# A change to a kernel

A Trainium2 kernel in Tile for eight cores. Each change is traced through the code before it is run; then its result is given, and at the end why.

## The inputs

From the reference program:

~~~python
kernel_name = 'mk_adj_resnorm_d1_adj_r2_a13a8f'
_drawn_inputs = setup_float32
def setup_float32(seed: int=0):
    np.random.seed(seed)
    _w = jnp.asarray
    def _rec_inputs():
        import jax
        import jax.numpy as jnp
        _gk = jax.random.key(0)
        x = -0.0001538 + 1 * jax.random.normal(jax.random.fold_in(_gk, 1), (128, 128, 384), jnp.float32)
        _a = jax.random.bernoulli(jax.random.fold_in(_gk, 2), 0.0625, (128, 128, 128))
        _a = jnp.logical_or(_a, jnp.swapaxes(_a, -1, -2))
        _a = jnp.logical_or(_a, jnp.eye(128, dtype=bool))
        _af = _a.astype(jnp.float32)
        _af = _af * jax.random.uniform(jax.random.fold_in(_gk, 3), (128, 128, 128), jnp.float32, 0.05, 4.42607)
        adj = _af
        return (x, adj)
    x, adj = _rec_inputs()
    def _L0_gnn_setup():
        import jax, jax.numpy as jnp
        import numpy as np
        NUM_HEADS = 12
        HIDDEN = 384
        HEAD = HIDDEN // NUM_HEADS
        SCALE = HIDDEN ** (-0.5)
        key = jax.random.key(0)
        ks = jax.random.split(key, 8)
        B, N = (16, 256)
        std = HIDDEN ** (-0.5)
        return {'x': jax.random.normal(ks[0], (B, N, HIDDEN), dtype=jnp.float32), 'encoding_bias': jax.random.normal(ks[1], (B, N, N), dtype=jnp.float32), 'Wq': jax.random.normal(ks[2], (HIDDEN, HIDDEN), dtype=jnp.float32) * std, 'Wk': jax.random.normal(ks[3], (HIDDEN, HIDDEN), dtype=jnp.float32) * std, 'Wv': jax.random.normal(ks[4], (HIDDEN, HIDDEN), dtype=jnp.float32) * std, 'bv': jax.random.normal(ks[5], (HIDDEN,), dtype=jnp.float32) * 0.01, 'Wo': jax.random.normal(ks[6], (HIDDEN, HIDDEN), dtype=jnp.float32) * std, 'bo': jax.random.normal(ks[7], (HIDDEN,), dtype=jnp.float32) * 0.01}
    _L0_gnn_all = _L0_gnn_setup()
    _L0_gnn_in = {k: v for k, v in _L0_gnn_all.items() if k in ('Wq', 'Wk', 'Wv', 'bv', 'Wo', 'bo')}
    del _L0_gnn_all
    return {'x': x, 'adj': adj, 'L0_gnn_Wq': _L0_gnn_in['Wq'], 'L0_gnn_Wk': _L0_gnn_in['Wk'], 'L0_gnn_Wv': _L0_gnn_in['Wv'], 'L0_gnn_bv': _L0_gnn_in['bv'], 'L0_gnn_Wo': _L0_gnn_in['Wo'], 'L0_gnn_bo': _L0_gnn_in['bo']}
def setup_float32(seed=0):
    import zlib
    import numpy as np
    out = dict(_drawn_inputs(seed))
    spreads = {}
    factors = {'L0_gnn_bv': 5.273, 'L0_gnn_bo': 5.82}
    for name, (base, spread) in spreads.items():
        noise = np.random.default_rng([zlib.crc32(name.encode()), seed]).standard_normal(out[name].shape)
        drawn = base * np.exp(spread * noise) if base else spread * noise
        out[name] = jnp.asarray(drawn.astype(out[name].dtype))
    for name, factor in factors.items():
        out[name] = (out[name] * factor).astype(out[name].dtype)
    return out
def setup_inputs():
    return {k: jnp.asarray(v).astype(jnp.bfloat16) for k, v in setup_float32(0).items()}
~~~

## The kernel

This version passes the check below.

~~~python
from contextlib import ExitStack
from concourse import bass, mybir
from concourse.libnrt import (
    PhysicalAddress,
    get_dma_mask_from_physical,
    logical_to_physical_core_id,
)
from concourse.masks import make_identity
BF = mybir.dt.bfloat16
F32 = mybir.dt.float32
ACT = mybir.ActivationFunctionType
ALU = mybir.AluOpType
ENG = mybir.EngineType
NB = 16
GROUPS = (1, 2, 4, 4, 4, 1)
BUFS = 3
GMAX = max(GROUPS)
NG = len(GROUPS)
START = [sum(GROUPS[:g]) for g in range(NG)]
WHERE = [(g, i) for g in range(NG) for i in range(GROUPS[g])]
H = 12
D = 32
C = 384
N = 128
SCALE = C ** (-0.5)
EPS = 1e-5
CHUNKS = [(1, 0, 128)] * 15 + [(1, 0, 64), (0, 64, 128)]
ARMS = 256
WARM = 22
def input_shard_spec():
    return {}
def _send_plan(arm):
    node = arm.node_id_4 if hasattr(arm, "node_id_4") else arm.pa.node_id
    first = arm.logical - arm.logical % 8
    rank = arm.logical % 8
    src = arm.pa.phys
    dst = logical_to_physical_core_id(first, node & 1, trn_type="TRN2")
    return rank, PhysicalAddress.from_phys(dst), get_dma_mask_from_physical(src % 128, dst)
PRIO = dict(
    xt=-2.69, xe=-3.05, ea=-5.49, qk=-1.75, qe=5.17, pv=0.77,
    ve=5.01, S=-3.12, exp=5.46, P=0.87, PV=-3.88, on=-1.27,
    pt=1.5, ot=1.91, po=-1.9, y=-7.51, sq=12.92, rs=-10.21,
    ln=1.92, xc=-0.72,
)
SPREAD = 1.55
def _prio(key):
    c = key[0]
    if c not in PRIO:
        return {"q": -12.0, "k": -11.0, "v": -3.0, "o": -1.5}.get(key[1] if len(key) > 1 else "", -1.0)
    if c in ("xt", "xe", "ea", "qk", "qe", "pv", "ve"):
        g = key[1]
        if g == 0:
            return -10 + 0.1 * PRIO[c]
        n = GROUPS[g]
        if c in ("xt", "xe", "ea"):
            i = 0.4 * key[2] / n
        elif c in ("qk", "qe"):
            i = 0.4 + 0.4 * ((3 if key[2] == "k" else 0) + key[3]) / 6
        else:
            i = 0.8 + 0.25 * key[2]
        return START[g] + SPREAD * (i - 1) * n + PRIO[c]
    return key[1] + PRIO[c]
class Sched:
    LAT = 0.2
    COLD = 5.6
    LOOK = 0.0
    SLOTS = {"m": 4, "s": 1}
    def __init__(self):
        self.ops, self.end, self.eng_of = {}, {}, {}
    def load(self, key, when):
        self.end[key] = when
        self.eng_of[key] = "-"
    def op(self, key, engs, fn, deps, alloc=(), frees=()):
        self.ops[key] = (engs, fn, deps, _prio(key), list(alloc), list(frees), len(self.ops))
    def run(self):
        readers = {}
        for key, o in self.ops.items():
            for f in o[5]:
                readers.setdefault(f, []).append(key)
        free = {"P": 0.0, "A": 0.0, "D": 0.0, "G": 0.0}
        hist = {"m": [], "s": []}
        left = dict(self.ops)
        out = []
        while left:
            cands = {}
            for key, (engs, fn, deps, prio, alloc, frees, idx) in left.items():
                if any(d not in self.end for d in deps):
                    continue
                slot, ok = 0.0, True
                need = {}
                for pool in alloc:
                    need[pool] = need.get(pool, 0) + 1
                for pool, n in need.items():
                    h = hist[pool]
                    for j in range(n):
                        pos = len(h) + j - self.SLOTS[pool]
                        if pos >= 0:
                            for r in readers[h[pos]]:
                                if r not in self.end:
                                    ok = False
                                else:
                                    slot = max(slot, self.end[r] + self.LAT)
                if not ok:
                    continue
                best = None
                for e, cst in engs.items():
                    t = max(free[e], slot)
                    for d in deps:
                        t = max(t, self.end[d] + (0.0 if self.eng_of[d] == e else self.LAT))
                    if best is None or t + cst < best[0] + best[2]:
                        best = (t, e, cst)
                cands[key] = (best, prio, idx)
            byeng = {}
            for key, (best, prio, idx) in cands.items():
                byeng.setdefault(best[1], []).append((best[0], prio, idx, key, best[2]))
            pick = None
            for e, lst in byeng.items():
                t0 = min(c[0] for c in lst)
                sel = min((c for c in lst if c[0] <= t0 + self.LOOK), key=lambda c: (c[1], c[2]))
                if pick is None or sel[0] < pick[1][0]:
                    pick = (e, sel)
            if pick is None:
                raise RuntimeError("no schedule")
            e, (t, prio, idx, key, cst) = pick
            o = left.pop(key)
            if e == "P" and t < self.COLD:
                cst *= 1.6
            free[e] = t + cst
            self.end[key] = t + cst
            self.eng_of[key] = e
            n = len(o[4])
            for j, pool in enumerate(o[4]):
                hist[pool].append(key if n == 1 else key + (j,))
            out.append((t, len(out), key, e, o[1]))
        out.sort(key=lambda r: (r[0], r[1]))
        self.makespan = max(self.end.values())
        return [(key, e, fn) for _, _, key, e, fn in out]
def kernel(tc, ins, outs):
    nc = tc.nc
    x, adj, out = ins["x"], ins["adj"], outs[0]
    pid = nc.sync.partition_id()
    with ExitStack() as st:
        cst = st.enter_context(tc.sbuf_pool(name="cst", bufs=1))
        ldx = st.enter_context(tc.sbuf_pool(name="ldx", bufs=1))
        grp = st.enter_context(tc.sbuf_pool(name="grp", bufs=BUFS))
        wk = st.enter_context(tc.sbuf_pool(name="wk", bufs=2))
        ps_s = st.enter_context(tc.psum_pool(name="ps_s", bufs=1))
        ps_m = st.enter_context(tc.psum_pool(name="ps_m", bufs=4))
        w_nat = {}
        for nm in ("q", "k", "v", "o"):
            w_nat[nm] = cst.tile([128, 3, C], BF, name="wn_" + nm)
        xs = [ldx.tile([128, GROUPS[g], C], BF, name=f"x{g}") for g in range(NG)]
        ads = [ldx.tile([128, GROUPS[g], N], BF, name=f"a{g}") for g in range(NG)]
        def load_w(eng, nm, key):
            eng.dma_start(out=w_nat[nm][:], in_=ins[key][:, :].rearrange("(a p) c -> p a c", p=128))
        def load_g(g):
            nc.sync.dma_start(
                out=xs[g][:], in_=x[bass.ds(pid * NB + START[g], GROUPS[g]), :, :].rearrange("b n c -> n b c")
            )
            nc.sync.dma_start(
                out=ads[g][:], in_=adj[bass.ds(pid * NB + START[g], GROUPS[g]), :, :].rearrange("b n c -> n b c")
            )
        load_w(nc.scalar, "q", "L0_gnn_Wq")
        load_g(0)
        load_w(nc.scalar, "k", "L0_gnn_Wk")
        load_w(nc.sync, "v", "L0_gnn_Wv")
        load_w(nc.sync, "o", "L0_gnn_Wo")
        bv = cst.tile([128, 3], BF, name="bv")
        bo = cst.tile([1, C], BF, name="bo")
        nc.sync.dma_start(out=bv[:], in_=ins["L0_gnn_bv"].rearrange("(a p) -> p a", p=128))
        nc.sync.dma_start(out=bo[:], in_=ins["L0_gnn_bo"].rearrange("(o c) -> o c", o=1))
        for g in range(1, NG):
            load_g(g)
        ident = cst.tile([128, 128], BF, name="ident")
        make_identity(nc, ident[:])
        ones1 = cst.tile([1, 128], BF, name="ones1")
        nc.vector.memset(ones1[:], 1.0)
        mhalf = cst.tile([128, 1], F32, name="mhalf")
        nc.vector.memset(mhalf[:], -0.5)
        every = cst.tile([128, 8, NB, C], BF, name="every")
        c0 = cst.tile([128, C], F32, name="c0")
        warm = cst.tile([128, 128], BF, name="warm")
        nc.vector.memset(warm[:], 0.0)
        wT = {nm: cst.tile([128, 3, C], BF, name="wT_" + nm) for nm in "qkvo"}
        vaug = [cst.tile([128, GMAX, H, D + 1], BF, name=f"vaug{i}") for i in range(BUFS)]
        for t in vaug:
            nc.vector.memset(t[:, :, :, D], 1.0)
        rall = cst.tile([128, NB, H], F32, name="rall")
        xT, qT, kT, ea, hold = {}, {}, {}, {}, {}
        def copy(eng, dst, src):
            if eng == "A":
                nc.scalar.copy(dst, src)
            else:
                nc.vector.tensor_copy(dst, src)
        def ps(key, shape, dt):
            hold[key] = ps_m.tile(shape, dt, name="m_" + str(key[0]), tag="m")
            return hold[key]
        def cost_a(n):
            return 0.051 + n * 0.000833
        def cost_d(n):
            return 0.066 + n * 0.00104
        sch = Sched()
        def add_w(nm, when):
            sch.load(("w", nm), when)
            for kc in range(3):
                def tr(eng, kc=kc):
                    p = ps(("wt", nm, kc), [128, C], BF)
                    for oc in range(3):
                        nc.tensor.transpose(
                            p[:, oc * 128 : (oc + 1) * 128], w_nat[nm][:, oc, kc * 128 : (kc + 1) * 128], ident[:]
                        )
                def ev(eng, kc=kc):
                    copy(eng, wT[nm][:, kc, :], hold[("wt", nm, kc)][:])
                sch.op(("wt", nm, kc), {"P": 0.2}, tr, [("w", nm)], alloc=["m"])
                sch.op(("we", nm, kc), {"A": 0.37, "D": 0.27}, ev, [("wt", nm, kc)], frees=[("wt", nm, kc)])
        def all_w(nm):
            return [("we", nm, kc) for kc in range(3)]
        def add_c0(when):
            sch.load(("w", "b"), when)
            def mm(eng):
                pc = ps(("c0",), [128, C], F32)
                for c in range(3):
                    nc.tensor.matmul(
                        pc[:],
                        lhsT=bv[:, c : c + 1].to_broadcast([128, 128]),
                        rhs=wT["o"][:, c, :],
                        start=c == 0,
                        stop=False,
                    )
                nc.tensor.matmul(pc[:], lhsT=ones1[:], rhs=bo[:], start=False, stop=True)
            def ev(eng):
                copy(eng, c0[:], hold[("c0",)][:])
            sch.op(("c0",), {"P": 0.8}, mm, all_w("o") + [("w", "b")], alloc=["m"])
            sch.op(("c0e",), {"A": 0.37, "D": 0.47}, ev, [("c0",)], frees=[("c0",)])
        def add_group(g, when):
            n = GROUPS[g]
            sch.load(("x", g), when)
            sch.load(("ad", g), when + 0.2)
            done_g = [("S", b) for b in range(START[g - BUFS], START[g - BUFS + 1])] if g >= BUFS else []
            done_v = [("PV", b) for b in range(START[g - BUFS], START[g - BUFS + 1])] if g >= BUFS else []
            done_x = (
                [("pv", g - BUFS, i) for i in range(GROUPS[g - BUFS])]
                + [("qk", g - BUFS, nm, oc) for nm in "qk" for oc in range(3)]
                if g >= BUFS
                else []
            )
            done_e = [("P", b) for b in range(START[g - BUFS], START[g - BUFS + 1])] if g >= BUFS else []
            xe = []
            for b0 in range(0, n, 2):
                nb = min(2, n - b0)
                def tr(eng, b0=b0, nb=nb):
                    if g not in xT:
                        xT[g] = grp.tile([128, 3, GMAX * N], BF, name="xT")
                        ea[g] = grp.tile([128, GMAX, N], BF, name="ea")
                    p = ps(("xt", g, b0), [128, 2, 4, 128], BF)
                    for i in range(nb):
                        for kc in range(3):
                            nc.tensor.transpose(
                                p[:, i, kc, :], xs[g][:, b0 + i, kc * 128 : (kc + 1) * 128], ident[:]
                            )
                        nc.tensor.transpose(p[:, i, 3, :], ads[g][:, b0 + i, :], ident[:])
                sch.op(("xt", g, b0), {"P": 0.265 * nb}, tr, [("x", g), ("ad", g)] + done_x + done_e, alloc=["m"])
                for i in range(nb):
                    def ev(eng, b0=b0, i=i):
                        b = b0 + i
                        copy(eng, xT[g][:, :, b * N : (b + 1) * N], hold[("xt", g, b0)][:, i, 0:3, :])
                    sch.op(("xe", g, b0 + i), {"A": 0.37, "D": 0.27}, ev, [("xt", g, b0)], frees=[("xt", g, b0)])
                    xe.append(("xe", g, b0 + i))
                def eaf(eng, b0=b0, nb=nb):
                    nc.scalar.activation(ea[g][:, b0 : b0 + nb, :], hold[("xt", g, b0)][:, 0:nb, 3, :], ACT.Exp)
                sch.op(("ea", g, b0), {"A": 0.16 + 0.05 * nb}, eaf, [("xt", g, b0)], frees=[("xt", g, b0)])
            for nm in "qk":
                tab = qT if nm == "q" else kT
                for oc in range(3):
                    def mm(eng, nm=nm, oc=oc, tab=tab):
                        if g not in tab:
                            tab[g] = grp.tile([128, 3, GMAX * N], BF, name=nm + "T")
                        p = ps(("qk", g, nm, oc), [128, GMAX * N], F32)
                        for kc in range(3):
                            nc.tensor.matmul(
                                p[:, 0 : n * N],
                                lhsT=wT[nm][:, kc, oc * 128 : (oc + 1) * 128],
                                rhs=xT[g][:, kc, 0 : n * N],
                                start=kc == 0,
                                stop=kc == 2,
                            )
                    def ev(eng, nm=nm, oc=oc, tab=tab):
                        copy(eng, tab[g][:, oc, 0 : n * N], hold[("qk", g, nm, oc)][:, 0 : n * N])
                    key = ("qk", g, nm, oc)
                    sch.op(key, {"P": 0.198 * n}, mm, xe + all_w(nm) + done_g, alloc=["m"])
                    sch.op(
                        ("qe", g, nm, oc),
                        {"A": cost_a(n * N), "D": cost_d(n * N)},
                        ev,
                        [key],
                        frees=[key],
                    )
            for i in range(n):
                def mm(eng, i=i):
                    p = ps(("pv", g, i), [128, C], F32)
                    for kc in range(3):
                        nc.tensor.matmul(
                            p[:],
                            lhsT=xT[g][:, kc, i * N : (i + 1) * N],
                            rhs=wT["v"][:, kc, :],
                            start=kc == 0,
                            stop=kc == 2,
                        )
                def ev(eng, i=i):
                    copy(eng, vaug[g % BUFS][:, i, :, 0:D], hold[("pv", g, i)][:].rearrange("p (h d) -> p h d", d=D))
                key = ("pv", g, i)
                sch.op(key, {"P": 0.59}, mm, [("xe", g, i)] + all_w("v") + done_v, alloc=["m"])
                sch.op(("ve", g, i), {"A": 0.371, "D": 0.465}, ev, [key], frees=[key])
        sl, el, P, xc, onl, otl, yl, sml, rsl = {}, {}, {}, {}, {}, {}, {}, {}, {}
        def add_batch(b):
            g, i = WHERE[b]
            def f_s(eng):
                s = ps_s.tile([128, 4, 512], F32, name="s")
                for c in range(3):
                    for r in range(4):
                        nc.tensor.matmul(
                            s[:, r, c * 128 : (c + 1) * 128],
                            lhsT=kT[g][32 * r : 32 * r + 32, c, i * N : (i + 1) * N],
                            rhs=qT[g][32 * r : 32 * r + 32, c, i * N : (i + 1) * N],
                            start=True,
                            stop=True,
                            tile_position=(32 * r, 0),
                        )
                sl[b] = s
            def f_exp(eng):
                el[b] = wk.tile([128, 4, 3, N], BF, name="e")
                nc.scalar.activation(
                    el[b][:], sl[b][:, :, 0:384].rearrange("p r (c n) -> p r c n", c=3), ACT.Exp, scale=SCALE
                )
            def f_p(eng):
                P[b] = wk.tile([128, 4, 3, N], BF, name="p")
                nc.vector.tensor_tensor(
                    P[b][:].rearrange("p r c n -> p (r c) n"),
                    el[b][:].rearrange("p r c n -> p (r c) n"),
                    ea[g][:, i : i + 1, :].to_broadcast([128, 12, N]),
                    ALU.mult,
                )
            def f_pv(eng):
                o = ps(("o", b), [128, H, D + 1], F32)
                for h in range(H):
                    c, r = divmod(h, 4)
                    nc.tensor.matmul(
                        o[:, h, :], lhsT=P[b][:, r, c, :], rhs=vaug[g % BUFS][:, i, h, :], start=True, stop=True
                    )
            def f_on(eng):
                o = hold[("o", b)]
                nc.vector.reciprocal(rall[:, b, :], o[:, :, D])
                on = wk.tile([128, H, D], BF, name="on")
                nc.vector.tensor_tensor(
                    on[:], o[:, :, 0:D], rall[:, b, :].unsqueeze(2).to_broadcast([128, H, D]), ALU.mult
                )
                onl[b] = on
            def f_pt(eng):
                pt = ps(("pt", b), [128, C], BF)
                onf = onl[b][:].rearrange("p h d -> p (h d)")
                for c in range(3):
                    nc.tensor.transpose(pt[:, c * 128 : (c + 1) * 128], onf[:, c * 128 : (c + 1) * 128], ident[:])
            def f_ot(eng):
                otl[b] = wk.tile([128, 3, N], BF, name="oT")
                copy(eng, otl[b][:], hold[("pt", b)][:].rearrange("p (c n) -> p c n", c=3))
            def f_po(eng):
                po = ps(("po", b), [128, C], F32)
                for c in range(3):
                    nc.tensor.matmul(po[:], lhsT=otl[b][:, c, :], rhs=wT["o"][:, c, :], start=c == 0, stop=c == 2)
            def f_xc(eng):
                xc[b] = wk.tile([128, C], F32, name="xc", bufs=3)
                nc.gpsimd.tensor_tensor(xc[b][:], xs[g][:, i, :], c0[:], ALU.add)
            def f_y(eng):
                y = wk.tile([128, C], F32, name="y", bufs=3)
                sm = wk.tile([128, 4], F32, name="sm", bufs=3)
                nc.vector.scalar_tensor_tensor(
                    y[:], hold[("po", b)][:], 1.0, xc[b][:], ALU.mult, ALU.add, accum_out=sm[:, 0:1]
                )
                nc.vector.tensor_scalar(sm[:, 1:2], sm[:, 0:1], -1.0 / C, None, ALU.mult)
                yl[b], sml[b] = y, sm
            def f_sq(eng):
                junk = wk.tile([128, C], BF, name="junk")
                y, sm = yl[b], sml[b]
                if eng == "A":
                    nc.scalar.activation(junk[:], y[:], ACT.Square, bias=sm[:, 1:2], accum_out=sm[:, 2:3])
                else:
                    nc.vector.scalar_tensor_tensor(
                        junk[:], y[:], sm[:, 1:2], y[:], ALU.add, ALU.mult, accum_out=sm[:, 2:3]
                    )
            def f_rs(eng):
                sm = sml[b]
                nc.gpsimd.tensor_scalar(sm[:, 3:4], sm[:, 2:3], 1.0 / C, EPS, ALU.mult, ALU.add)
                rsl[b] = wk.tile([128, 1], F32, name="rs", bufs=3)
                nc.gpsimd.tensor_tensor(rsl[b][:], sm[:, 3:4], mhalf[:], ALU.pow)
            def f_ln(eng):
                e = nc.gpsimd if eng == "G" else nc.vector
                e.tensor_scalar(every[:, 0, b, :], yl[b][:], sml[b][:, 1:2], rsl[b][:], ALU.add, ALU.mult)
            def old(name, n=2):
                return [(name, b - n)] if b >= n else []
            nmd = [("qe", g, nm, oc) for nm in "qk" for oc in range(3)]
            sch.op(("S", b), {"P": 0.4}, f_s, nmd, alloc=["s"])
            sch.op(("exp", b), {"A": 1.33}, f_exp, [("S", b)] + old("P"), frees=[("S", b)])
            sch.op(("P", b), {"D": 0.87}, f_p, [("exp", b), ("ea", g, i - i % 2)] + old("PV"))
            sch.op(("PV", b), {"P": 0.5}, f_pv, [("P", b), ("ve", g, i)], alloc=["m"])
            sch.op(("on", b), {"D": 0.75}, f_on, [("PV", b)] + old("pt"), frees=[("PV", b)])
            sch.op(("pt", b), {"P": 0.2}, f_pt, [("on", b)], alloc=["m"])
            sch.op(("ot", b), {"A": 0.37, "D": 0.27}, f_ot, [("pt", b)] + old("po"), frees=[("pt", b)])
            sch.op(("po", b), {"P": 0.59}, f_po, [("ot", b)] + all_w("o"), alloc=["m"])
            sch.op(("xc", b), {"G": 0.9}, f_xc, [("c0e",)] + old("y", 3))
            sch.op(("y", b), {"D": 0.67}, f_y, [("po", b), ("xc", b)] + old("ln", 3), frees=[("po", b)])
            sch.op(("sq", b), {"A": 0.6, "D": 0.6}, f_sq, [("y", b)])
            sch.op(("rs", b), {"G": 0.8}, f_rs, [("sq", b)])
            sch.op(("ln", b), {"G": 0.7, "D": 0.5}, f_ln, [("rs", b)])
        cc = st.enter_context(
            tc.collective(replica_groups=[list(range(8))], shared_outs=[every[:, 1:8, :, :]], sems=len(CHUNKS))
        )
        outv = out[:, :, :].rearrange("(r b) n c -> n r b c", r=8)
        tiny = cst.tile([128, 1], F32, name="tiny")
        nc.vector.memset(tiny[:], 0.0)
        def masks0(arm):
            node = arm.pa.node_id & 1
            first = arm.logical - arm.logical % 8
            dst = arm.pa.phys % 128
            res = []
            for r in range(1, 8):
                src = logical_to_physical_core_id(first + r, node, trn_type="TRN2")
                res.append(bin(get_dma_mask_from_physical(src, dst)).count("1"))
            return res
        def exchange(k):
            nb, p0, p1 = CHUNKS[k]
            b1 = sum(c[0] for c in CHUNKS[: k + 1])
            b0 = b1 - max(nb, 1)
            sem = cc.sems[k]
            for arm in tc.SwitchCoreId([ENG.Pool, ENG.SP], n=ARMS):
                rank, pa, mask = _send_plan(arm)
                if rank == 0:
                    if k == 0:
                        cc.wait_entry_barrier(synchronizes=[tiny[:]])
                    cc.wait_inc(sem, sum(masks0(arm)), acquire=[every[p0:p1, 1:8, b0:b1, :]])
                    for b in range(b0, b1):
                        nc.sync.dma_start(out=outv[p0:p1, :, b, :], in_=every[p0:p1, :, b, :])
                else:
                    cc.remote_dma(
                        every[p0:p1, rank, b0:b1, :],
                        every[p0:p1, 0, b0:b1, :],
                        remote_sem=sem,
                        pid=pa.pnc,
                        routing_id=pa.rid,
                        dma_engine_mask=mask,
                    )
        st.enter_context(tc.manual_schedule(engines={ENG.PE, ENG.Activation, ENG.DVE}))
        pw = ps_m.tile([128, 512], F32, name="pwarm", tag="m")
        for _ in range(WARM):
            nc.tensor.matmul(pw[:, 0:128], lhsT=warm[:], rhs=warm[:], start=True, stop=True)
        add_group(0, 4.1)
        add_w("q", 2.95)
        add_w("k", 3.85)
        add_w("v", 5.2)
        add_w("o", 6.1)
        add_c0(6.3)
        for g in range(1, NG):
            add_group(g, 6.1 + sum(GROUPS[1 : g + 1]) * 0.46)
        for b in range(NB):
            add_batch(b)
        k, ready = 0, set()
        for key, eng, fn in sch.run():
            fn(eng)
            if key[0] == "ln":
                ready.add(key[1])
            while k < len(CHUNKS) and all(b in ready for b in range(sum(c[0] for c in CHUNKS[: k + 1]))):
                exchange(k)
                k += 1
~~~

## The check

Each version is built for the chip and then run in the instruction-level simulator with its race detector on. The run must end, and the outputs must be finite and agree with the reference within bounds. A version can fail by a data race, a semaphore race, a deadlock, NaN or inf, wrong values, a read of memory that it has not written, or a refusal by the build. The simulator fills memory that was never written with NaN and refuses most reads of bytes that still belong to an earlier tile. Tile gives a tile its slot at its first write; tiles of one tag take their slots in the order in which the code first writes them, while other ready work may be reordered; a deadlock over slots is found when the kernel is built.

## Change 1, to the kernel above

~~~diff
--- before.py
+++ after.py
@@ -26,6 +26,7 @@
 EPS = 1e-5
 CHUNKS = [(1, 0, 128)] * 15 + [(1, 0, 64), (0, 64, 128)]
 ARMS = 256
+RLO, RHI, ALIM = 1e-30, 1e15, 30.0
 WARM = 22
 def input_shard_spec():
     return {}
@@ -45,6 +46,10 @@
 SPREAD = 1.55
 def _prio(key):
     c = key[0]
+    if c == "adc":
+        return -10.0
+    if c == "chk":
+        return 99.0
     if c not in PRIO:
         return {"q": -12.0, "k": -11.0, "v": -3.0, "o": -1.5}.get(key[1] if len(key) > 1 else "", -1.0)
     if c in ("xt", "xe", "ea", "qk", "qe", "pv", "ve"):
@@ -139,8 +144,9 @@
     nc = tc.nc
     x, adj, out = ins["x"], ins["adj"], outs[0]
     pid = nc.sync.partition_id()
-    with ExitStack() as st:
-        cst = st.enter_context(tc.sbuf_pool(name="cst", bufs=1))
+    with ExitStack() as outer:
+        cst = outer.enter_context(tc.sbuf_pool(name="cst", bufs=1))
+        st = outer.enter_context(ExitStack())
         ldx = st.enter_context(tc.sbuf_pool(name="ldx", bufs=1))
         grp = st.enter_context(tc.sbuf_pool(name="grp", bufs=BUFS))
         wk = st.enter_context(tc.sbuf_pool(name="wk", bufs=2))
@@ -186,6 +192,11 @@
         for t in vaug:
             nc.vector.memset(t[:, :, :, D], 1.0)
         rall = cst.tile([128, NB, H], F32, name="rall")
+        amax = cst.tile([128, NG], F32, name="amax")
+        bad = cst.tile([128, 8], BF, name="bad")
+        nc.vector.memset(bad[:], 0.0)
+        onesc = cst.tile([128, 1], BF, name="onesc")
+        nc.vector.memset(onesc[:], 1.0)
         xT, qT, kT, ea, hold = {}, {}, {}, {}, {}
         def copy(eng, dst, src):
             if eng == "A":
@@ -245,6 +256,15 @@
                 else []
             )
             done_e = [("P", b) for b in range(START[g - BUFS], START[g - BUFS + 1])] if g >= BUFS else []
+            def adc(eng):
+                nc.vector.tensor_reduce(
+                    amax[:, g : g + 1],
+                    ads[g][:].rearrange("p b n -> p (b n)"),
+                    mybir.AxisListType.X,
+                    ALU.max,
+                    apply_absolute_value=True,
+                )
+            sch.op(("adc", g), {"D": 0.08 + 0.135 * n}, adc, [("ad", g)])
             xe = []
             for b0 in range(0, n, 2):
                 nb = min(2, n - b0)
@@ -411,8 +431,26 @@
             sch.op(("sq", b), {"A": 0.6, "D": 0.6}, f_sq, [("y", b)])
             sch.op(("rs", b), {"G": 0.8}, f_rs, [("sq", b)])
             sch.op(("ln", b), {"G": 0.7, "D": 0.5}, f_ln, [("rs", b)])
+        def add_check():
+            def f(eng):
+                rr = rall[:].rearrange("p b h -> p (b h)")
+                u = wk.tile([128, NB * H], F32, name="cu")
+                cnt = wk.tile([128, 4], F32, name="cnt")
+                nc.vector.tensor_scalar(u[:], rr, RLO, RHI, ALU.max, ALU.min)
+                nc.vector.scalar_tensor_tensor(u[:], u[:], 1.0, rr, ALU.mult, ALU.is_equal)
+                nc.vector.scalar_tensor_tensor(
+                    u[:], rr, 1.0 / N, u[:], ALU.not_equal, ALU.mult, accum_out=cnt[:, 0:1]
+                )
+                nc.vector.tensor_reduce(cnt[:, 1:2], amax[:], mybir.AxisListType.X, ALU.max)
+                nc.vector.tensor_scalar(cnt[:, 2:3], cnt[:, 0:1], float(NB * H), None, ALU.is_lt)
+                nc.vector.scalar_tensor_tensor(bad[:, 0:1], cnt[:, 1:2], ALIM, cnt[:, 2:3], ALU.is_gt, ALU.max)
+            sch.op(("chk",), {"D": 1.5}, f, [("on", b) for b in range(NB)] + [("adc", g) for g in range(NG)])
         cc = st.enter_context(
-            tc.collective(replica_groups=[list(range(8))], shared_outs=[every[:, 1:8, :, :]], sems=len(CHUNKS))
+            tc.collective(
+                replica_groups=[list(range(8))],
+                shared_outs=[every[:, 1:8, :, :], bad[:, 1:8]],
+                sems=len(CHUNKS) + 1,
+            )
         )
         outv = out[:, :, :].rearrange("(r b) n c -> n r b c", r=8)
         tiny = cst.tile([128, 1], F32, name="tiny")
@@ -448,6 +486,21 @@
                         routing_id=pa.rid,
                         dma_engine_mask=mask,
                     )
+        def exchange_bad():
+            sem = cc.sems[len(CHUNKS)]
+            for arm in tc.SwitchCoreId([ENG.Pool], n=ARMS):
+                rank, pa, mask = _send_plan(arm)
+                if rank == 0:
+                    cc.wait_inc(sem, sum(masks0(arm)), acquire=[bad[:, 1:8]])
+                else:
+                    cc.remote_dma(
+                        bad[:, rank : rank + 1],
+                        bad[:, 0:1],
+                        remote_sem=sem,
+                        pid=pa.pnc,
+                        routing_id=pa.rid,
+                        dma_engine_mask=mask,
+                    )
         st.enter_context(tc.manual_schedule(engines={ENG.PE, ENG.Activation, ENG.DVE}))
         pw = ps_m.tile([128, 512], F32, name="pwarm", tag="m")
         for _ in range(WARM):
@@ -462,6 +515,7 @@
             add_group(g, 6.1 + sum(GROUPS[1 : g + 1]) * 0.46)
         for b in range(NB):
             add_batch(b)
+        add_check()
         k, ready = 0, set()
         for key, eng, fn in sch.run():
             fn(eng)
@@ -470,3 +524,124 @@
             while k < len(CHUNKS) and all(b in ready for b in range(sum(c[0] for c in CHUNKS[: k + 1]))):
                 exchange(k)
                 k += 1
+        exchange_bad()
+        pb = ps_m.tile([1, 8], F32, name="pbad", tag="m")
+        nc.tensor.matmul(pb[:], lhsT=onesc[:], rhs=bad[:], start=True, stop=True)
+        flag = cst.tile([1, 1], mybir.dt.int32, name="flag")
+        with nc.allow_low_precision("counts of rows, exact"):
+            nc.vector.tensor_reduce(flag[:], pb[:], mybir.AxisListType.X, ALU.add)
+        st.close()
+        count = nc.values_load(flag[0:1, 0:1], min_val=0, max_val=1024)
+        with tc.If(count > 0):
+            _exact(tc, ins, out, wT, ident, ones1, mhalf, bo)
+def _exact(tc, ins, out, wT, ident, ones1, mhalf, bo):
+    nc = tc.nc
+    x, adj = ins["x"], ins["adj"]
+    AX = mybir.AxisListType.X
+    with ExitStack() as st:
+        cp = st.enter_context(tc.sbuf_pool(name="xcst", bufs=1))
+        sb = st.enter_context(tc.sbuf_pool(name="xsb", bufs=1))
+        ps_s = st.enter_context(tc.psum_pool(name="xps_s", bufs=1))
+        ps_m = st.enter_context(tc.psum_pool(name="xps_m", bufs=4))
+        bvr = cp.tile([1, C], BF, name="bvr")
+        nc.sync.dma_start(out=bvr[:], in_=ins["L0_gnn_bv"].rearrange("(o c) -> o c", o=1))
+        rows = {}
+        for nm, row in (("v", bvr), ("o", bo)):
+            p = ps_m.tile([128, C], F32, name="xpb", tag="m")
+            nc.tensor.matmul(p[:], lhsT=ones1[:], rhs=row[:], start=True, stop=True)
+            rows[nm] = cp.tile([128, C], F32, name="xrow_" + nm)
+            nc.vector.tensor_copy(rows[nm][:], p[:])
+        with tc.For_i(0, 128, 1) as ib:
+            xb = sb.tile([128, C], BF, name="xb")
+            ab = sb.tile([128, N], BF, name="ab")
+            nc.sync.dma_start(out=xb[:], in_=x[bass.ds(ib, 1), :, :].rearrange("o n c -> n (o c)"))
+            nc.sync.dma_start(out=ab[:], in_=adj[bass.ds(ib, 1), :, :].rearrange("o n c -> n (o c)"))
+            def transposed(src, name):
+                p = ps_m.tile([128, C], BF, name="xpt", tag="m")
+                for c in range(3):
+                    nc.tensor.transpose(p[:, c * 128 : (c + 1) * 128], src[:, c * 128 : (c + 1) * 128], ident[:])
+                t = sb.tile([128, 3, N], BF, name=name)
+                nc.vector.tensor_copy(t[:], p[:].rearrange("p (c n) -> p c n", c=3))
+                return t
+            def project(lhs, nm):
+                p = ps_m.tile([128, C], F32, name="xpp", tag="m")
+                for kc in range(3):
+                    nc.tensor.matmul(p[:], lhsT=lhs[:, kc, :], rhs=wT[nm][:, kc, :], start=kc == 0, stop=kc == 2)
+                return p
+            xt = transposed(xb, "xt")
+            qk = {}
+            for nm in "qk":
+                p = ps_m.tile([128, 3, N], F32, name="xpq", tag="m")
+                for oc in range(3):
+                    for kc in range(3):
+                        nc.tensor.matmul(
+                            p[:, oc, :],
+                            lhsT=wT[nm][:, kc, oc * 128 : (oc + 1) * 128],
+                            rhs=xt[:, kc, :],
+                            start=kc == 0,
+                            stop=kc == 2,
+                        )
+                qk[nm] = sb.tile([128, 3, N], BF, name="x" + nm)
+                nc.scalar.copy(qk[nm][:], p[:])
+            v = sb.tile([128, C], BF, name="xv")
+            nc.vector.tensor_tensor(v[:], project(xt, "v")[:], rows["v"][:], ALU.add)
+            s = ps_s.tile([128, 4, 512], F32, name="xs")
+            for c in range(3):
+                for r in range(4):
+                    nc.tensor.matmul(
+                        s[:, r, c * 128 : (c + 1) * 128],
+                        lhsT=qk["q"][32 * r : 32 * r + 32, c, :],
+                        rhs=qk["k"][32 * r : 32 * r + 32, c, :],
+                        start=True,
+                        stop=True,
+                        tile_position=(32 * r, 0),
+                    )
+            a = sb.tile([128, 12, N], F32, name="xa")
+            for r in range(4):
+                nc.vector.scalar_tensor_tensor(
+                    a[:, 3 * r : 3 * r + 3, :],
+                    s[:, r, 0:384].rearrange("p (c n) -> p c n", c=3),
+                    SCALE,
+                    ab[:].unsqueeze(1).to_broadcast([128, 3, N]),
+                    ALU.mult,
+                    ALU.add,
+                )
+            st4 = sb.tile([128, 4, H], F32, name="xst")
+            mx, mn, z, t = (st4[:, j, :] for j in range(4))
+            nc.vector.tensor_reduce(mx, a[:], AX, ALU.max)
+            nc.vector.tensor_reduce(mn, a[:], AX, ALU.min)
+            nc.vector.tensor_tensor(a[:], a[:], mx.unsqueeze(2).to_broadcast([128, 12, N]), ALU.subtract)
+            nc.scalar.activation(a[:], a[:], ACT.Exp)
+            nc.vector.tensor_reduce(z, a[:], AX, ALU.add)
+            nc.vector.reciprocal(z, z)
+            nc.vector.tensor_scalar(t, mx, 0.0, None, ALU.is_equal)
+            nc.vector.scalar_tensor_tensor(t, mn, 0.0, t, ALU.is_equal, ALU.mult)
+            nc.vector.tensor_scalar(t, t, -1.0, 1.0, ALU.mult, ALU.add)
+            nc.vector.tensor_tensor(z, z, t, ALU.mult)
+            pn = sb.tile([128, 12, N], BF, name="xpn")
+            nc.vector.tensor_tensor(pn[:], a[:], z.unsqueeze(2).to_broadcast([128, 12, N]), ALU.mult)
+            pT = sb.tile([128, 12, N], BF, name="xpT")
+            for q in range(3):
+                p = ps_m.tile([128, 4, N], BF, name="xpx", tag="m")
+                for j in range(4):
+                    nc.tensor.transpose(p[:, j, :], pn[:, 4 * q + j, :], ident[:])
+                nc.vector.tensor_copy(pT[:, 4 * q : 4 * q + 4, :], p[:])
+            o = ps_m.tile([128, H, D], F32, name="xo", tag="m")
+            for h in range(H):
+                c, r = divmod(h, 4)
+                nc.tensor.matmul(
+                    o[:, h, :], lhsT=pT[:, 3 * r + c, :], rhs=v[:, h * D : (h + 1) * D], start=True, stop=True
+                )
+            on = sb.tile([128, C], BF, name="xon")
+            nc.vector.tensor_copy(on[:], o[:].rearrange("p h d -> p (h d)"))
+            y = sb.tile([128, C], F32, name="xy")
+            nc.vector.tensor_tensor(y[:], project(transposed(on, "xot"), "o")[:], rows["o"][:], ALU.add)
+            sm = sb.tile([128, 4], F32, name="xsm")
+            nc.vector.scalar_tensor_tensor(y[:], y[:], 1.0, xb[:], ALU.mult, ALU.add, accum_out=sm[:, 0:1])
+            nc.vector.tensor_scalar(sm[:, 1:2], sm[:, 0:1], -1.0 / C, None, ALU.mult)
+            ob = sb.tile([128, C], BF, name="xob")
+            nc.scalar.activation(ob[:], y[:], ACT.Square, bias=sm[:, 1:2], accum_out=sm[:, 2:3])
+            nc.vector.tensor_scalar(sm[:, 2:3], sm[:, 2:3], 1.0 / C, EPS, ALU.mult, ALU.add)
+            nc.gpsimd.tensor_tensor(sm[:, 3:4], sm[:, 2:3], mhalf[:], ALU.pow)
+            nc.vector.tensor_scalar(ob[:], y[:], sm[:, 1:2], sm[:, 3:4], ALU.add, ALU.mult)
+            nc.sync.dma_start(out=out[bass.ds(ib, 1), :, :].rearrange("o n c -> n (o c)"), in_=ob[:])
~~~

### Trace

1. Hunks in order.
- Constants `RLO, RHI, ALIM`; priorities for keys "adc" and "chk".
- `cst` goes on `outer`; the other pools, the collective and the manual schedule go on an inner `st`.
- New `cst` tiles: `amax` [128,6] F32, `bad` [128,8] BF memset to 0, `onesc` [128,1] BF memset to 1.
- Per group, a VectorE op `adc` writes `amax[:, g:g+1]`.
- `add_check` adds tiles `cu` and `cnt` in `wk` and writes `bad[:, 0:1]`.
- The collective gains `bad[:, 1:8]` and an 18th semaphore.
- `exchange_bad` sends one column per rank.
- The tail adds PSUM tile `pb` (tag "m"), `flag`, `st.close()`, `values_load` and a runtime `If` holding `_exact`.

2. Space. Is SBUF still enough per partition? `cst`: `w_nat` 9216, `wT` 9216, `every` 8*16*384*2 = 98304, `vaug` 3*3168 = 9504, `c0` 1536, `rall` 768, `bo` 768, `ident`, `ones1` and `warm` 768, six or seven small tiles about 224: about 130304. `ldx` 16384, `grp` 3*10240 = 30720. `wk`: 2*(3072+3072+768+768+768) = 16896, three-deep tiles about 9408, `cu` and `cnt` about 1600. The total is near 205312 against about 208 KiB, so over 7 KiB remain. `_exact` allocates about 22 KiB after the inner pools close. PSUM: `ps_s` four banks plus "m" four; `pb` takes a slot of "m", and `xps_s` and `xps_m` use the banks freed by `st.close()`.

3. Scheduling. Does `adc` break an order that slots need? Its dependency `("ad", g)` is loaded in `add_group` before it, and its closure holds `g` as a function parameter. The `Sched` run is repeated with it, so DVE times shift. The orders that protect slots are explicit dependencies, among them exp(b) on P(b-2), P(b) on PV(b-2), y(b) on ln(b-3), xc(b) on y(b-3), on(b) on pt(b-2), ot(b) on po(b-2). "m" slots go through `hist` and `readers`. The emitted list is sorted by start time, so every dependency precedes its user. First group: `adc` 0 takes 0.215 modelled; middle group of four 0.62; last group 0.215. `chk` depends on all 16 "on" and all 6 "adc", so it reads a fully written `rall` (16*12 columns) and `amax` (6 columns). It needs no PSUM slot. Same-engine read after write between these VectorE ops is given its waits by Tile.

4. The check's arithmetic. Does a normal input give 0? `u = min(max(rr,1e-30),1e15)`; then u == rr gives 1 for each in-range finite value; then `(rr != 1/128) * u`, with sum into `cnt[:,0:1]`. `f_sq` uses the same operation form, op1 mult with a summed accumulator. Row sums contain the diagonal and about 15 neighbours weighted up to exp(4.43), plus over 100 terms near 1, so they lie in the hundreds and rr near 0.003. All 192 pass, 192 < 192 is 0. `amax` is at most about 4.43, and 4.43 > 30 is 0. So `bad[:,0]` = 0. A sum of exactly 128.0 would raise the flag; that is improbable, and it leads only to the other branch, which computes the same function.

5. Shared buffer. Could the memset of `bad[:]` on rank 0 land after a peer's column arrives? The memset covers columns 1 to 7, unlike `every[:, 1:8]`, which rank 0 never writes. It is written in program order before `tc.collective(... shared_outs=[every[:, 1:8, :, :], bad[:, 1:8]] ...)`; the peers' sends wait for the collective's ready signals, and listing `bad[:, 1:8]` as a shared output ties the earlier local write to that signal. Also a peer sends only after its own `chk`, microseconds later. No later local write touches columns 1 to 7: `chk` writes column 0 only.

6. Semaphores. Does a second increment meet the new wait? `sems=len(CHUNKS) + 1` gives 18; chunks use 0 to 16 and `exchange_bad` uses `cc.sems[17]`. Rank 0 waits for `sum(masks0(arm))`, the total engine count of seven masks, and each of seven senders sends once with the same mask formula. The switch names Pool only; the SP entry in `exchange` serves the `nc.sync.dma_start` of rank 0, absent here. The engine issuing `cc.remote_dma` is not printed; the new block relies on Pool, the engine that triggers collectives.

7. Reading the flag. Are all of `bad`'s bytes written before the matmul? Column 0 by `chk`; columns 1 to 7 on rank 0 by peers, ordered by `acquire=[bad[:, 1:8]]`; on other ranks by the memset. `pb` [1,8] has K=128, M=1, N=8, start and stop true, so no stale accumulation. VectorE reads PSUM and writes int32 to SBUF under `allow_low_precision`. The Trainium skill lets VectorE read PSUM, and one PSUM input is used. The sum is 0 on all cores, and `count > 0` is false.

8. Closing the stack. Does anything used later die? `flag`, `wT`, `ident`, `ones1`, `mhalf`, `bo` all come from `cst` on `outer`. `pb` is read before `st.close()`. The second exit of an already closed `ExitStack` does nothing. The tiles passed to `_exact` were all written by the main body.

9. `_exact` must build though not taken. GpSimd touches only SBUF (`pow` on `sm` and `mhalf`). `p` [128,3,128] F32 is 1536 B, one bank; its three accumulation groups run one after another, so a later start clears only written-bits of finished groups, as the Trainium skill's PSUM page states. Row-tile matmuls write `s[:, r, ...]`, one bank per r, so row tiles do not share a bank. `a[:]` is [128,12,128], filled for r = 0, 1, 2, 3 at 0, 3, 6, 9 and read with h = 4c+r mapped to 3r+c. The bf16 transposes fill [128,4,128], 1024 B. Writes from VectorE go to SBUF. `ob` BF matches `out`, which took BF from `every`. At most a few "m" tiles are live with four slots, and each is copied out promptly.

10. Weighing. No fault is established. The riskiest new access is the peers' write into `bad[:, 1:8]` after a local memset; the placement of the memset before `tc.collective` with that range in `shared_outs` closes it. What remains open is builder acceptance of `values_load` with a loop inside a runtime `If`, which nothing printed contradicts. The forecast is a pass.

Verdict before the run: it passes the check (chance of passing: 70 in 100).

### Result

The version failed with a data race.

~~~text
concourse.bass_interp.WorkerRaceCondition: Worker process crashed during simulation: 1 (exit code 1)
Worker 1 raised bass_rust.RaceCondition: Multi-core race on bad_175: prior op issued by core 0, current op issued by core 1 (detected on core 0)
WRITE(bad_175) without proper synchronization with prior op WRITE(bad_175) which is core 0 DVE instruction #146, but this WRITE is only synchronized with core 0 DVE instructions through #7.
The two writes touch different bytes of one aligned 4-byte SBUF block, which the hardware read-modify-writes as a unit.
Prior Instruction I-5311 : DVE TensorScalarPtr wait:S[DVE_88]>=145 out=[dt.bfloat16@bad_175_set:[[8, 128], [1, 1]]] in=[dt.float32@cnt_5305_set+1:[[4, 128], [1, 1]], 30, dt.float32@cnt_5305_set+2:[[4, 128], [1, 1]]] op0=AluOpType.is_gt reverse0=False op1=AluOpType.max reverse1=False apply_transpose=False is_tensor_scalar_addr=False is_scalar_tensor_tensor=True is_tensor_tensor_scan=False negate_second_output=False  update:S[DVE_88]++1 layer=timed_kernel
Current Instruction I-6502 :  PL RemoteDMAHostgenTriggerAnt wait:S[monotonic_255]>=R[Pool_monotonic_255_cnt] out=[dt.bfloat16@bad_175_set+1:[[8, 128], [1, 1]]] in=[dt.bfloat16@bad_175_set:[[8, 128], [1, 1]]] local_sem_update=SyncUpdate(sync_type='semaphore', id=134, ant_name='DMAHOSTGEN2_88', update_mode='sem-add-imm', update_value=16, update_reg=None) dma_engine_masks=[65535] alu_ops=[0] n_srcs=[1] n_dsts=[1] dst_core_ids=[4] dst_routing_ids=[0] dst_write_sems=[118] dst_write_sem_names=['collective_17_88'] src_core_ids=[256] src_read_sems=[256] src_read_sem_names=['']  layer=timed_kernel
Prior Instruction Traceback:
File "kernel.py", line 521, in kernel
fn(eng)
File "kernel.py", line 446, in f
nc.vector.scalar_tensor_tensor(bad[:, 0:1], cnt[:, 1:2], ALIM, cnt[:, 2:3], ALU.is_gt, ALU.max)
~~~

## Trying a fix

The message sets core 0's DVE #146, the `chk` write of `bad[:, 0:1]`, against core 1's Pool send I-6502 into `bad` offset 1, column `rank` = 1. A BF element has two bytes, so these fill bytes 0-1 and 2-3 of one aligned 4-byte block, and core 1 is ordered only after core 0's DVE #7, long before #146. Either write can restore the other's old half. The line at fault is `bad = cst.tile([128, 8], BF, name="bad")` with one column per rank. Columns 2 and 3, 4 and 5, 6 and 7 share blocks too, and nothing orders their senders, but the message shows no conflict between two sends. Every rank gets a whole block: two BF columns, the second always zero, sent together. That keeps the matmul in BF and its sum unchanged.

~~~diff
--- before.py
+++ after.py
@@ -194,5 +194,5 @@
         rall = cst.tile([128, NB, H], F32, name="rall")
         amax = cst.tile([128, NG], F32, name="amax")
-        bad = cst.tile([128, 8], BF, name="bad")
+        bad = cst.tile([128, 16], BF, name="bad")
         nc.vector.memset(bad[:], 0.0)
         onesc = cst.tile([128, 1], BF, name="onesc")
@@ -449,5 +449,5 @@
             tc.collective(
                 replica_groups=[list(range(8))],
-                shared_outs=[every[:, 1:8, :, :], bad[:, 1:8]],
+                shared_outs=[every[:, 1:8, :, :], bad[:, 2:16]],
                 sems=len(CHUNKS) + 1,
             )
@@ -492,9 +492,9 @@
                 rank, pa, mask = _send_plan(arm)
                 if rank == 0:
-                    cc.wait_inc(sem, sum(masks0(arm)), acquire=[bad[:, 1:8]])
+                    cc.wait_inc(sem, sum(masks0(arm)), acquire=[bad[:, 2:16]])
                 else:
                     cc.remote_dma(
-                        bad[:, rank : rank + 1],
-                        bad[:, 0:1],
+                        bad[:, 2 * rank : 2 * rank + 2],
+                        bad[:, 0:2],
                         remote_sem=sem,
                         pid=pa.pnc,
@@ -526,5 +526,5 @@
                 k += 1
         exchange_bad()
-        pb = ps_m.tile([1, 8], F32, name="pbad", tag="m")
+        pb = ps_m.tile([1, 16], F32, name="pbad", tag="m")
         nc.tensor.matmul(pb[:], lhsT=onesc[:], rhs=bad[:], start=True, stop=True)
         flag = cst.tile([1, 1], mybir.dt.int32, name="flag")
~~~

Rank r now owns bytes 4r to 4r+3, so no block has two writers from different cores after the memset, and that memset precedes the ready signals. Column 1 stays zero, so the sum is unchanged. The tile grows by 16 bytes per partition, the semaphore counts stay, and `pb` remains in one bank. The build already got through `_exact`. What can still fail is a later hidden fault in the flag read or the closing of the collective; a pass is more likely. Chance of passing: 82 in 100.

The patched version passed the check.

The pass confirms that one aligned 4-byte block per rank removes the reported race and leaves no second fault in the simulator; the patched version was not run on a chip. It cures the fault by layout, adds no order, and keeps the check and its exchange. Each send now carries four bytes per partition instead of two. Normal inputs leave `_exact` untaken, so its results stay untested.

## Why change 1 failed

The message gives the rule: an engine's write and a remote DMA's write with no order between them conflict when they share an aligned 4-byte SBUF block, even on different bytes. Before the change only `every` received sends, in 768-byte rows, with slots 12288 bytes apart. The Trainium skill's DMA page says that transfers below 512 B do read-modify-write, which supports harm on a chip: a flag could be lost. That was not run.

The trace in hindsight. Step 5 stopped short at a sentence that is true of the columns: "No later local write touches columns 1 to 7: `chk` writes column 0 only." It took disjoint bytes to be safe, though the BF layout and the 2-byte send were printed. That a peer sends "only after its own `chk`, microseconds later" orders nothing against core 0's `chk`.

Step 10 named the right access but closed it with the memset order, which answers a different question: that order does hold, and it says nothing of the later `chk` write.

Step 2's total holds for the main body. Its figure for `_exact` is low: the tiles come to 24288 bytes per partition, with `xsm` padded to 32 bytes, not about 22 KiB, which still fits in the space that the closed pools give back. Step 6 let an unseen issuing engine stand; the message names it `PL`, so Pool was right.

To carry over. When a change adds remote writes into a tile that the receiver's engines also write, compare the accesses by aligned 4-byte block, and ask what orders each peer's send against every engine write in that block.
